# A change to a kernel

A Trainium2 kernel in raw Bass. Each change is traced through the code before it is run; then its result is given, and at the end why.

## The inputs

From the reference program:

~~~python
kernel_name = 'mk_adj_resnorm_d1_adj_r2_be6616'
_drawn_inputs = setup_inputs
def setup_inputs(seed: int=0):
    np.random.seed(seed)
    _w = jnp.asarray
    def _rec_inputs():
        import jax
        import jax.numpy as jnp
        _gk = jax.random.key(seed)
        x = -0.0002928 + 1 * jax.random.normal(jax.random.fold_in(_gk, 1), (8, 1024, 128), jnp.float32)
        _w = (1.0 + jnp.arange(1024, dtype=jnp.float32)) ** (-0.5)
        _w = _w / _w.mean()
        _pij = jnp.clip(0.0078125 * _w[:, None] * _w[None, :], 0.0, 1.0)
        _a = jax.random.uniform(jax.random.fold_in(_gk, 2), (8, 1024, 1024)) < _pij
        adj = _a.astype(jnp.int32)
        return (x, adj)
    x, adj = _rec_inputs()
    def _L0_gnn_setup():
        import jax, jax.numpy as jnp
        import numpy as np
        LEAKY_SLOPE = 0.2
        NEG_INF = -9000000000000000.0
        def _edge_scores(h, a_k):
            e = jnp.einsum('bid,bjd->bij', h * a_k[:, 0], h)
            return jax.nn.leaky_relu(e, negative_slope=LEAKY_SLOPE)
        key = jax.random.key(seed)
        k1, k2, k3, k4, k5, k6 = jax.random.split(key, 6)
        B, N, D = (32, 256, 128)
        hidden = jax.random.normal(k1, (B, N, D), dtype=jnp.float32)
        adj = jax.random.randint(k2, (B, N, N), 0, 5, dtype=jnp.int32)
        a_0 = jax.random.normal(k3, (D, 1), dtype=jnp.float32)
        a_1 = jax.random.normal(k4, (D, 1), dtype=jnp.float32)
        a_2 = jax.random.normal(k5, (D, 1), dtype=jnp.float32)
        a_3 = jax.random.normal(k6, (D, 1), dtype=jnp.float32)
        return {'hidden': hidden, 'adj': adj, 'a_0': a_0, 'a_1': a_1, 'a_2': a_2, 'a_3': a_3}
    _L0_gnn_all = _L0_gnn_setup()
    _L0_gnn_in = {k: v for k, v in _L0_gnn_all.items() if k in ('a_0', 'a_1', 'a_2', 'a_3')}
    del _L0_gnn_all
    return {'x': x, 'adj': adj, 'L0_gnn_a_0': _L0_gnn_in['a_0'], 'L0_gnn_a_1': _L0_gnn_in['a_1'], 'L0_gnn_a_2': _L0_gnn_in['a_2'], 'L0_gnn_a_3': _L0_gnn_in['a_3']}
def setup_inputs(seed=0):
    import zlib
    import numpy as np
    out = dict(_drawn_inputs(seed))
    spreads = {}
    factors = {}
    for name, (base, spread) in spreads.items():
        noise = np.random.default_rng([zlib.crc32(name.encode()), seed]).standard_normal(out[name].shape)
        drawn = base * np.exp(spread * noise) if base else spread * noise
        out[name] = jnp.asarray(drawn.astype(out[name].dtype))
    for name, factor in factors.items():
        out[name] = (out[name] * factor).astype(out[name].dtype)
    return out
~~~

## The kernel

This version passes the check below. Lines that stand in the diff are not repeated here, as marked.

~~~python
from contextlib import ExitStack
import concourse.bass as bass
from concourse import mybir
ALU = mybir.AluOpType
ACT = mybir.ActivationFunctionType
AX = mybir.AxisListType
F32 = mybir.dt.float32
F32R = mybir.dt.float32r
I32 = mybir.dt.int32
P = 128
SLOPE = 0.2
BIG = 2.0 ** 90
EPS = 1e-5
HALF = 512
PERIOD = 16
def gat_residual_norm(nc, x, adj, a_0, a_1, a_2, a_3, out):
    B, N, D = x.shape
    TB = N // P
    T = B * TB
    G = HALF // P
# ... lines 21 to 30 stand in the diff
        def sb(name, shape, dt=F32):
            return ctx.enter_context(nc.sbuf_tensor(name, shape, dt))
        def psum(name, shape):
            return ctx.enter_context(nc.psum_tensor(name, shape, F32))
        def sem(name):
            return ctx.enter_context(nc.semaphore(name))
        adj_sb = sb("adj_sb", [P, RA, N], I32)
        mask = sb("mask", [P, RM, N])
        leaky = sb("leaky", [P, P * TB * (TB + 1) // 2])
        masked = sb("masked", [P, 2, N])
        probs = sb("probs", [P, 2, N])
        probsT = sb("probsT", [P, 2, TB, HALF])
        h_hi = sb("h_hi", [P, 2, N], F32R)
        h_lo = sb("h_lo", [P, 2, N], F32R)
        u_hi = sb("u_hi", [P, 2, N], F32R)
        u_lo = sb("u_lo", [P, 2, N], F32R)
        hT = sb("hT", [P, N])
        uT = sb("uT", [P, N])
        x_turn = sb("x_turn", [P, TB, D])
# ... lines 50 to 56 stand in the diff
        negmax = sb("negmax", [P, PERIOD])
        oldmin = sb("oldmin", [P, 2])
        rowsum = sb("rowsum", [P, PERIOD])
        rinv = sb("rinv", [P, G])
        stats = sb("stats", [P, G, 6])
        moments = sb("moments", [P, 2, G, 2])
        rstd = sb("rstd", [P, G])
        negmean = sb("negmean", [P, G])
        lifted = sb("lifted", [P, TB])
        uniform = sb("uniform", [P, TB])
        uneven = sb("uneven", [P, TB])
        odd = sb("odd", [P, TB])
        warm = sb("warm", [P, 1])
        ones = sb("ones", [P, 1])
        odd_rows = sb("odd_rows", [P, 1])
        verdict = sb("verdict", [1, 1], I32)
        S = psum("S", [P, 2, N])
        turned = psum("turned", [P, 2, HALF])
        mix = psum("mix", [P, HALF])
        aux = psum("aux", [P, HALF])
        adj_loaded = [sem(f"adj_loaded{i}") for i in range(RA // 2)]
        a_loaded = sem("a_loaded")
        x_turn_loaded = sem("x_turn_loaded")
        x_loaded = [sem(f"x_loaded{i}") for i in range(2)]
        stored = sem("stored")
        consts_ready = sem("consts_ready")
        consts_step = sem("consts_step")
        mask_ready = sem("mask_ready")
        xT_ready = sem("xT_ready")
        hT_ready = sem("hT_ready")
        u_ready = sem("u_ready")
        split_part = sem("split_part")
        split_ready = sem("split_ready")
        S_ready = sem("S_ready")
        copied = sem("copied")
        leaky_ready = sem("leaky_ready")
        old_masked = sem("old_masked")
        masked_ready = sem("masked_ready")
        probs_ready = sem("probs_ready")
        turned_ready = sem("turned_ready")
        probsT_ready = sem("probsT_ready")
        mix_step = sem("mix_step")
        mixT_ready = sem("mixT_ready")
        back_ready = sem("back_ready")
        rinv_ready = sem("rinv_ready")
        y_ready = sem("y_ready")
        stats_ready = sem("stats_ready")
# ... lines 104 to 110 stand in the diff
        verdict_ready = sem("verdict_ready")
        dve_turn = sem("dve_turn")
        pool_turn = sem("pool_turn")
        sp_turn = sem("sp_turn")
        g_loaded = sem("g_loaded")
        g_x_loaded = sem("g_x_loaded")
        g_xT_ready = sem("g_xT_ready")
        g_hT_ready = sem("g_hT_ready")
        g_rowsT_ready = sem("g_rowsT_ready")
        g_u_ready = sem("g_u_ready")
        g_S_ready = sem("g_S_ready")
        g_edges_ready = sem("g_edges_ready")
        g_cand_ready = sem("g_cand_ready")
        g_best_ready = sem("g_best_ready")
        g_leaky_ready = sem("g_leaky_ready")
        g_max_ready = sem("g_max_ready")
        g_probs_ready = sem("g_probs_ready")
        g_turned_ready = sem("g_turned_ready")
        g_probsT_ready = sem("g_probsT_ready")
        g_mixed = sem("g_mixed")
        g_rinv_ready = sem("g_rinv_ready")
        g_y_ready = sem("g_y_ready")
        g_stats_ready = sem("g_stats_ready")
        g_moments_ready = sem("g_moments_ready")
        g_norm_step = sem("g_norm_step")
        g_normed_ready = sem("g_normed_ready")
        g_stored = sem("g_stored")
        g_done = sem("g_done")
# ... lines 139 to 145 stand in the diff
            for s in range(0, FIRST):
                step(0, s)
            with eng.Fori(0, (LAST - FIRST) // PERIOD) as r:
                for s in range(FIRST, FIRST + PERIOD):
                    step(r, s)
            for s in range(LAST, END):
                step(0, s)
        def own_turn(eng, r, turns):
            if not isinstance(r, int):
                eng.sem_inc(turns, 1)
        def leaky_cols(J, c0, c1):
            at = P * (TB * J - J * (J - 1) // 2) - P * J
            return leaky[:, at + c0:at + c1]
        out_g = out.rearrange("b (g k p) d -> (b g) p k d", k=G, p=P)
        adj_p = adj.rearrange("b (q k p) n -> (b q) p k n", k=2, p=P)
        x_b = x.rearrange("b (t p) d -> b p t d", p=P)
        R = 4
        g_rows, g_u, g_best = y[:, 1, 0], uT[:, 0:R * P], probs[:, 0]
        g_probsT = probsT[:, 0, :, 0:P]
        out_t = out.rearrange("b (t p) d -> (b t) p d", p=P)
        x_t = x.rearrange("b (t p) d -> (b t) p d", p=P)
        adj_t = adj.rearrange("b (t p) n -> (b t) p n", p=P)
        def general(eng, per_batch, per_tile):
            eng.wait_ge(verdict_ready, 1)
            rows = eng.value_load(verdict[0:1, 0:1])
            with eng.If(rows > 0):
                with eng.Fori(0, B) as b:
                    if per_batch:
                        per_batch(b)
                    with eng.Fori(0, TB) as t:
                        per_tile(b * TB + t)
        block = ctx.enter_context(nc.Block())
        @block.sync
        def _(sp):
            sp.dma_start(x_turn[:], x_b[0]).then_inc(x_turn_loaded, 16)
            sp.dma_start(adj_sb[:, 0:2, :], adj_p[0]).then_inc(adj_loaded[0], 16)
# ... lines 182 to 215 stand in the diff
                sp.dma_start(x_sb[:, 0], x_b[b]).then_inc(g_x_loaded, 16)
            def tile(n):
                sp.wait_ge(g_done, n + 1)
                sp.sem_inc(g_turn["sp"], 1)
                sp.dma_start(adj_sb[:, 0], adj_t[n]).then_inc(g_loaded, 16)
# ... lines 221 to 227 stand in the diff
            general(sp, load_x, tile)
        @block.gpsimd
        def _(pool):
            nc.gpsimd.memset(ident[:], 0.0).then_inc(consts_step, 1)
            nc.gpsimd.memset(minus_half[:], -0.5)
            nc.gpsimd.memset(ones[:], 1.0)
            nc.gpsimd.memset(odd[:], 0.0)
            pool.wait_ge(consts_step, 1)
            nc.gpsimd.affine_select(out=ident[:], in_=ident[:], compare_op=ALU.not_equal, fill=1.0, base=0,
                                    pattern=[[-1, P]], channel_multiplier=1).then_inc(consts_ready, 1)
            def make_mask(r, t):
                pool.wait_ge(adj_loaded[t // 2 % (RA // 2)], due(r, 16 * PERIOD // RA, 16 * (t // RA + 1)))
                if t >= RM:
                    pool.wait_ge(masked_ready, due(r, PERIOD, t - RM + 1))
                own_turn(pool, r, pool_turn)
                nc.gpsimd.tensor_scalar(mask[:, t % RM], adj_sb[:, t % RA], -1.0, BIG, ALU.add, ALU.mult) \
                    .then_inc(mask_ready, 1)
            def split_high(r, n):
                pool.wait_ge(hT_ready, due(r, 2 * BATCHES, 2 * n + 2))
                own_turn(pool, r, pool_turn)
                b = n % 2
                nc.gpsimd.tensor_scalar(h_hi[:, b], hT[:], 1.0, 0.0, ALU.mult, ALU.add).then_inc(split_part, 1)
                nc.gpsimd.tensor_scalar(u_hi[:, b], hT[:], a_sb[:, 0:1], 0.0, ALU.mult, ALU.add).then_inc(split_part, 1)
                nc.gpsimd.tensor_scalar(uT[:], hT[:], a_sb[:, 0:1], 0.0, ALU.mult, ALU.add).then_inc(u_ready, 1)
            def split_low_h(r, n):
                pool.wait_ge(split_part, due(r, 2 * BATCHES, 2 * n + 1))
                nc.gpsimd.tensor_tensor(h_lo[:, n % 2], hT[:], h_hi[:, n % 2].bitcast(F32), ALU.subtract) \
                    .then_inc(split_ready, 1)
            def split_low_u(r, n):
                pool.wait_ge(split_part, due(r, 2 * BATCHES, 2 * n + 2))
                pool.wait_ge(u_ready, due(r, BATCHES, n + 1))
                nc.gpsimd.tensor_tensor(u_lo[:, n % 2], uT[:], u_hi[:, n % 2].bitcast(F32), ALU.subtract) \
# ... lines 260 to 277 stand in the diff
            split_high(0, 0)
            split_low_h(0, 0)
            split_low_u(0, 0)
            make_mask(0, 0)
            make_mask(0, 1)
            def step(r, s):
                n = s // TB + 1
                if s + 2 < T:
                    make_mask(r, s + 2)
                if n < B and s % TB == 3:
                    split_high(r, n)
                if n < B and s % TB == 4:
# ... lines 290 to 298 stand in the diff
                pool.wait_ge(g_done, n + 1)
                pool.sem_inc(g_turn["pool"], 1)
                nc.gpsimd.tensor_scalar(negmean[:, 0:1], moments[:, 0, 0, 0:1], -1.0, 0.0, ALU.mult, ALU.add) \
                    .then_inc(g_norm_step, 1)
                nc.gpsimd.tensor_scalar(rstd[:, 0:1], moments[:, 0, 0, 1:2], EPS, 1.0, ALU.add, ALU.mult) \
                    .then_inc(g_norm_step, 1)
                pool.wait_ge(g_norm_step, n * 3 + 2)
                nc.gpsimd.tensor_tensor(rstd[:, 0:1], rstd[:, 0:1], minus_half[:, 0:1], ALU.pow) \
# ... lines 307 to 313 stand in the diff
        def _(pe):
# ... lines 315 to 326 stand in the diff
                if J == 0:
                    pe.wait_ge(split_ready, due(r, 2 * BATCHES, 2 * (t // TB) + 2))
                if t >= 2:
                    pe.wait_ge(leaky_ready, due(r, PERIOD, t - 1))
                    if (t - 2) % TB:
                        pe.wait_ge(old_masked, due(r, OLD * BATCHES, OLD * ((t - 2) // TB) + (t - 2) % TB))
                pieces = [(max(J * P, c), c + HALF) for c in (0, HALF) if J * P < c + HALF]
                rows = slice(J * P, (J + 1) * P)
                for n, (u, h) in enumerate([(u_lo, h_hi), (u_hi, h_lo), (u_hi, h_hi)]):
                    for c0, c1 in pieces:
                        mm = nc.tensor.matmul(S[:, slot, c0:c1], u[:, b, rows], h[:, b, c0:c1],
                                              start=(n == 0), stop=(n == 2))
                for K in range(J):
                    if K == J - 1:
                        pe.wait_ge(leaky_ready, due(r, PERIOD, t))
                    mm = nc.tensor.transpose(S[:, slot, K * P:(K + 1) * P],
                                             leaky_cols(K, J * P, (J + 1) * P), ident[:])
# ... lines 344 to 349 stand in the diff
                    for k in range(G):
                        j = half * G + k
                        mm = nc.tensor.transpose(turned[:, half, k * P:(k + 1) * P],
                                                 probs[:, t % 2, j * P:(j + 1) * P], ident[:])
                    mm.then_inc(turned_ready, 1)
            def mix_part(r, g, q):
                b = g // 2 % 2
# ... lines 357 to 372 stand in the diff
            pe.wait_ge(consts_ready, 1)
            turn_x(0, 0, 0)
            turn_x(0, 0, 1)
            def step(r, s):
# ... lines 377 to 392 stand in the diff
            def turn_batch(b):
                pe.wait_ge(g_x_loaded, b * 16 + 16)
                for half in range(2):
                    if half:
                        pe.wait_ge(g_hT_ready, b * 2 + 1)
                    for k in range(G):
                        mm = nc.tensor.transpose(aux[:, k * P:(k + 1) * P], x_sb[:, 0, half * G + k], ident[:])
                    mm.then_inc(g_xT_ready, 1)
                pe.wait_ge(g_hT_ready, b * 2 + 2)
                pe.sem_inc(g_turn["pe"], 1)
            def tile(n):
                pe.wait_ge(g_loaded, n * 32 + 32)
                nc.tensor.transpose(turned[:, 0, 0:P], g_rows, ident[:]).then_inc(g_rowsT_ready, 1)
                pe.wait_ge(g_u_ready, n + 1)
                for k in range(R):
                    if k >= 2:
                        pe.wait_ge(g_cand_ready, n * R + k - 1)
                    for c in (0, HALF):
                        mm = nc.tensor.matmul(S[:, k % 2, c:c + HALF], g_u[:, k * P:(k + 1) * P], hT[:, c:c + HALF],
                                              start=True, stop=True)
                    mm.then_inc(g_S_ready, 1)
                pe.wait_ge(g_probs_ready, n + 1)
                for j in range(TB):
                    mm = nc.tensor.transpose(turned[:, j // G, j % G * P:(j % G + 1) * P],
                                             probs[:, 1, j * P:(j + 1) * P], ident[:])
                mm.then_inc(g_turned_ready, 1)
                pe.wait_ge(g_probsT_ready, n + 1)
                for j in range(TB):
                    mm = nc.tensor.matmul(mix[:, 0:D], g_probsT[:, j], x_sb[:, 0, j], start=(j == 0), stop=(j == TB - 1))
                mm.then_inc(g_mixed, 1)
            general(pe, turn_batch, tile)
        @block.scalar
        def _(act):
            act.wait_ge(consts_ready, 1)
            nc.scalar.activation(warm[:], ident[:, 0:1], ACT.Exp)
            def copy_x(r, n, half):
# ... lines 429 to 435 stand in the diff
                nc.scalar.copy(leaky_cols(J, J * P, N), S[:, t % 2, J * P:N]).then_inc(copied, 1)
            def exp(r, t):
                act.wait_ge(masked_ready, due(r, PERIOD, t + 1))
                if t >= 2:
                    act.wait_ge(turned_ready, due(r, 2 * PERIOD, 2 * (t - 1)))
                c = t % PERIOD
                nc.scalar.activation(probs[:, t % 2], masked[:, t % 2], ACT.Exp, bias=negmax[:, c:c + 1],
                                     scale=-1.0, accum_out=rowsum[:, c:c + 1]).then_inc(probs_ready, 1)
            def copy_turned(r, t, half):
                g, k = t // G, t % G
                act.wait_ge(turned_ready, due(r, 2 * PERIOD, 2 * t + 1 + half))
                if g >= 2 and k == 0 and half == 0:
                    act.wait_ge(mix_step, due(r, PERIOD, G * (g - 1)))
                nc.scalar.copy(probsT[:, g % 2, half * G:(half + 1) * G, k * P:(k + 1) * P],
# ... lines 450 to 473 stand in the diff
                    act.wait_ge(g_xT_ready, b * 2 + 1 + half)
                    nc.scalar.copy(hT[:, half * HALF:(half + 1) * HALF], aux[:]).then_inc(g_hT_ready, 1)
            def tile(n):
                act.wait_ge(g_max_ready, n + 1)
                nc.scalar.activation(probs[:, 1], g_best, ACT.Exp, bias=negmax[:, 0:1],
                                     accum_out=rowsum[:, 0:1]).then_inc(g_probs_ready, 1)
                act.wait_ge(g_turned_ready, n + 1)
                nc.scalar.copy(g_probsT, turned[:].rearrange("p h (j i) -> p (h j) i", j=G)).then_inc(g_probsT_ready, 1)
# ... lines 482 to 528 stand in the diff
                nc.vector.tensor_scalar(lifted[:], most, -BIG / 2, None, ALU.is_lt)
                nc.vector.tensor_scalar(uniform[:], sums, float(N), None, ALU.is_equal).then_inc(odd_step, 1)
                dve.wait_ge(odd_step, due(r, 4 * BATCHES, 4 * n + 1))
                nc.vector.scalar_tensor_tensor(out=uneven[:], in0=most, scalar=BIG / 2, in1=uniform[:],
                                               op0=ALU.is_gt, op1=ALU.is_gt).then_inc(odd_step, 1)
                dve.wait_ge(odd_step, due(r, 4 * BATCHES, 4 * n + 2))
                nc.vector.tensor_tensor(odd[:], odd[:], lifted[:], ALU.max).then_inc(odd_step, 1)
# ... lines 536 to 549 stand in the diff
            dve.wait_ge(counted, 1)
            nc.vector.tensor_copy(verdict[:], aux[0:1, 0:1]).then_inc(verdict_ready, 1)
            def tile(n):
                dve.wait_ge(g_rowsT_ready, n + 1)
                for k in range(R):
                    ins = nc.vector.tensor_scalar(g_u[:, k * P:(k + 1) * P], turned[:, 0, 0:P], a_sb[:, k:k + 1],
                                                  None, ALU.mult)
                ins.then_inc(g_u_ready, 1)
                for k in range(R):
                    if k:
                        dve.wait_ge(g_cand_ready, n * R + k)
                    nc.vector.tensor_scalar(mask[:, 0], adj_sb[:, 0], float(k + 1), -1.0, ALU.is_equal, ALU.add) \
                        .then_inc(g_edges_ready, 1)
                    dve.wait_ge(g_edges_ready, n * R + k + 1)
                    dve.wait_ge(g_S_ready, n * R + k + 1)
                    if k >= 2:
                        dve.wait_ge(g_best_ready, n * (R - 1) + k - 1)
                    nc.vector.scalar_tensor_tensor(out=masked[:, 0] if k else g_best, in0=mask[:, 0], scalar=BIG,
                                                   in1=S[:, k % 2], op0=ALU.mult, op1=ALU.add).then_inc(g_cand_ready, 1)
                    if k:
                        dve.wait_ge(g_cand_ready, n * R + k + 1)
                        nc.vector.tensor_tensor(g_best, g_best, masked[:, 0], ALU.max).then_inc(g_best_ready, 1)
                dve.wait_ge(g_best_ready, n * (R - 1) + R - 1)
                nc.vector.scalar_tensor_tensor(out=g_best, in0=g_best, scalar=SLOPE, in1=g_best,
                                               op0=ALU.mult, op1=ALU.max).then_inc(g_leaky_ready, 1)
                dve.wait_ge(g_leaky_ready, n + 1)
                nc.vector.tensor_reduce(negmax[:, 0:1], g_best, AX.X, ALU.max, negate=True).then_inc(g_max_ready, 1)
                dve.wait_ge(g_mixed, n + 1)
                nc.vector.reciprocal(rinv[:, 0:1], rowsum[:, 0:1]).then_inc(g_rinv_ready, 1)
                dve.wait_ge(g_rinv_ready, n + 1)
                nc.vector.scalar_tensor_tensor(out=y[:, 0, 0], in0=mix[:, 0:D], scalar=rinv[:, 0:1], in1=g_rows,
                                               op0=ALU.mult, op1=ALU.add).then_inc(g_y_ready, 1)
                dve.wait_ge(g_y_ready, n + 1)
                nc.vector.bn_stats(stats[:, 0], y[:, 0, 0]).then_inc(g_stats_ready, 1)
                dve.wait_ge(g_stats_ready, n + 1)
                dve.sem_inc(g_turn["dve"], 1)
                nc.vector.bn_aggr(moments[:, 0, 0], stats[:, 0]).then_inc(g_moments_ready, 1)
            general(dve, None, tile)
_INS=['x','adj','L0_gnn_a_0','L0_gnn_a_1','L0_gnn_a_2','L0_gnn_a_3']
def kernel(**inputs):
    import numpy as _np
    import concourse.bacc as _bacc
    from concourse import mybir as _mybir
    from concourse.bass_utils import run_bass_kernel_spmd as _run
    nc = _bacc.Bacc("TRN2", target_bir_lowering=False, num_devices=1)
    arrays, args = {}, []
    for name in _INS:
        a = _np.ascontiguousarray(inputs[name])
        arrays[f"in_{name}_dram"] = a
        args.append(nc.dram_tensor(f"in_{name}_dram", a.shape, _mybir.dt.from_np(a.dtype), kind="ExternalInput").ap())
    args.append(nc.dram_tensor("out_0_dram", (8,1024,128), _mybir.dt.float32, kind="ExternalOutput").ap())
    gat_residual_norm(nc, *args)
    r = _run(nc, [arrays], core_ids=[0])
    return r.results[0]["out_0_dram"]
~~~

## The check

Each version is built for the chip and then run in the instruction-level simulator with its race detector on. The run must end, and the outputs must be finite and agree with the reference within bounds. A version can fail by a data race, a semaphore race, a deadlock, NaN or inf, wrong values, a read of memory that it has not written, or a refusal by the build. The simulator fills memory that was never written with NaN and refuses most reads of bytes that still belong to an earlier tile.

## Change 1, to the kernel above

~~~diff
--- before.py
+++ after.py
@@ -21,10 +21,11 @@
     NG = T // G
     BATCHES, GROUPS = PERIOD // TB, PERIOD // G
     assert D == P and N == 2 * HALF and T % PERIOD == 0 and PERIOD == 2 * TB
-    FIRST = TB
-    LAST = T - TB
-    MIX, BACK = 6, 11
-    END = G * (NG - 1) + BACK + 1
+    FIRST = PERIOD
+    LAST = T - PERIOD
+    TURN, REST = 2, 11
+    MIX, BACK, NORM, STORE = 6, 11, 15, 17
+    END = G * (NG - 1) + STORE + 1
     OLD = TB - 1
     RA, RM = 8, 4
     with ExitStack() as ctx:
@@ -50,7 +51,7 @@
         x_sb = sb("x_sb", [P, 2, TB, D])
         mixT = sb("mixT", [P, HALF])
         y = sb("y", [P, 2, G, D])
-        normed = sb("normed", [P, 2, G, D])
+        normed = sb("normed", [P, G, D])
         ident = sb("ident", [P, P])
         a_sb = sb("a_sb", [P, 4])
         minus_half = sb("minus_half", [P, G])
@@ -104,7 +105,6 @@
         moments_ready = sem("moments_ready")
         norm_step = sem("norm_step")
         normed_ready = sem("normed_ready")
-        normed_free = sem("normed_free")
         odd_step = sem("odd_step")
         odd_ready = sem("odd_ready")
         counted = sem("counted")
@@ -139,7 +139,6 @@
         g_turn = {e: sem(f"g_turn_{e}") for e in ("sp", "pool", "dve", "pe")}
         def due(r, per_period, count):
             return count if isinstance(r, int) else r * per_period + count
-        START = 2
         def index(r, per_period, n):
             return n if isinstance(r, int) else r * per_period + n
         def steps(eng, step):
@@ -182,34 +181,36 @@
             for k, a in enumerate((a_0, a_1, a_2, a_3)):
                 sp.dma_start(a_sb[:, k:k + 1], a).then_inc(a_loaded, 16)
             sp.dma_start(x_sb[:, 0], x_b[0]).then_inc(x_loaded[0], 16)
-            for q in range(1, RA // 2):
+            sp.dma_start(adj_sb[:, 2:4, :], adj_p[1]).then_inc(adj_loaded[1], 16)
+            sp.wait_ge(xT_ready, 2)
+            sp.dma_start(x_turn[:], x_b[1]).then_inc(x_turn_loaded, 16)
+            sp.dma_start(x_sb[:, 1], x_b[1]).then_inc(x_loaded[1], 16)
+            for q in range(2, RA // 2):
                 sp.dma_start(adj_sb[:, 2 * q:2 * q + 2, :], adj_p[q]).then_inc(adj_loaded[q], 16)
             def step(r, s):
-                n = s // TB + 1
-                if s % TB == 0 and n < B:
-                    sp.wait_ge(xT_ready, due(r, 2 * BATCHES, 2 * n))
-                    own_turn(sp, r, sp_turn)
-                    sp.dma_start(x_turn[:], x_b[index(r, BATCHES, n)]).then_inc(x_turn_loaded, 16)
                 if s % 2 == 0 and s + RA < T:
                     sp.wait_ge(mask_ready, due(r, PERIOD, s + 2))
                     own_turn(sp, r, sp_turn)
                     q = (s + RA) // 2
                     sp.dma_start(adj_sb[:, s % RA:s % RA + 2, :], adj_p[index(r, PERIOD // 2, q)]) \
                         .then_inc(adj_loaded[q % (RA // 2)], 16)
-                if s % TB == TB - 1 and n < B:
-                    if s > TB:
-                        sp.wait_ge(y_ready, due(r, GROUPS, START + 2 * (n - 1)))
-                        own_turn(sp, r, sp_turn)
+                n = s // TB + 2
+                if s % TB == TB - 3 and n < B:
+                    sp.wait_ge(xT_ready, due(r, 2 * BATCHES, 2 * n))
+                    own_turn(sp, r, sp_turn)
+                    sp.dma_start(x_turn[:], x_b[index(r, BATCHES, n)]).then_inc(x_turn_loaded, 16)
+                n = s // TB
+                if s % TB == 3 and 2 <= n < B:
+                    sp.wait_ge(y_ready, due(r, PERIOD, TB * (n - 1)))
+                    own_turn(sp, r, sp_turn)
                     sp.dma_start(x_sb[:, n % 2], x_b[index(r, BATCHES, n)]).then_inc(x_loaded[n % 2], 16)
-                g = (s - BACK) // G
-                if (s - BACK) % G == 0 and g >= 0:
-                    sp.wait_ge(normed_ready, due(r, GROUPS, START + g + 1))
+                g, at = divmod(s - STORE, G)
+                if at == 0 and g >= 0:
+                    sp.wait_ge(normed_ready, due(r, GROUPS, g + 1))
                     own_turn(sp, r, sp_turn)
-                    sp.dma_start(out_g[index(r, GROUPS, g)], normed[:, g % 2]).then_inc(stored, 16)
-                    sp.wait_ge(stored, due(r, 16 * GROUPS, 16 * (g + 1)))
-                    sp.sem_inc(normed_free, 1)
-            sp.sem_inc(normed_free, START)
+                    sp.dma_start(out_g[index(r, GROUPS, g)], normed[:]).then_inc(stored, 16)
             steps(sp, step)
+            sp.wait_ge(stored, 16 * NG)
             def load_x(b):
                 sp.wait_ge(g_done, b * TB + 1)
                 sp.sem_inc(g_turn["sp"], 1)
@@ -221,7 +222,7 @@
                 sp.dma_start(g_rows, x_t[n]).then_inc(g_loaded, 16)
                 sp.wait_ge(g_normed_ready, n + 1)
                 sp.sem_inc(g_turn["sp"], 1)
-                sp.dma_start(out_t[n], normed[:, 0, 0]).then_inc(g_stored, 16)
+                sp.dma_start(out_t[n], normed[:, 0]).then_inc(g_stored, 16)
                 sp.wait_ge(g_stored, n * 16 + 16)
                 sp.sem_inc(g_done, 1)
             sp.sem_inc(g_done, 1)
@@ -260,18 +261,20 @@
                     .then_inc(split_ready, 1)
             def norm(r, g):
                 b = g % 2
-                pool.wait_ge(moments_ready, due(r, GROUPS, g + 1))
-                pool.wait_ge(normed_ready, due(r, GROUPS, START + g))
+                pool.wait_ge(moments_ready, due(r, PERIOD, G * (g + 1)))
+                if g >= 1:
+                    pool.wait_ge(normed_ready, due(r, GROUPS, g))
                 own_turn(pool, r, pool_turn)
                 nc.gpsimd.tensor_scalar(negmean[:], moments[:, b, :, 0], -1.0, 0.0, ALU.mult, ALU.add).then_inc(norm_step, 1)
                 nc.gpsimd.tensor_scalar(rstd[:], moments[:, b, :, 1], EPS, 1.0, ALU.add, ALU.mult).then_inc(norm_step, 1)
                 pool.wait_ge(norm_step, due(r, 3 * GROUPS, 3 * g + 2))
                 nc.gpsimd.tensor_tensor(rstd[:], rstd[:], minus_half[:], ALU.pow).then_inc(norm_step, 1)
                 pool.wait_ge(norm_step, due(r, 3 * GROUPS, 3 * g + 3))
-                pool.wait_ge(normed_free, due(r, GROUPS, START + g - 1))
+                if g >= 1:
+                    pool.wait_ge(stored, due(r, 16 * GROUPS, 16 * g))
                 own_turn(pool, r, pool_turn)
                 for k in range(G):
-                    ins = nc.gpsimd.tensor_scalar(normed[:, b, k], y[:, b, k], negmean[:, k:k + 1],
+                    ins = nc.gpsimd.tensor_scalar(normed[:, k], y[:, b, k], negmean[:, k:k + 1],
                                                   rstd[:, k:k + 1], ALU.add, ALU.mult)
                 ins.then_inc(normed_ready, 1)
             pool.wait_ge(a_loaded, 64)
@@ -290,9 +293,8 @@
                     split_low_h(r, n)
                 if n < B and s % TB == 5:
                     split_low_u(r, n)
-                if (s - BACK) % G == 0 and s >= BACK:
-                    norm(r, (s - BACK) // G)
-            pool.sem_inc(normed_ready, START)
+                if (s - NORM) % G == 0 and s >= NORM:
+                    norm(r, (s - NORM) // G)
             steps(pool, step)
             def tile(n):
                 pool.wait_ge(g_moments_ready, n + 1)
@@ -307,7 +309,7 @@
                     .then_inc(g_norm_step, 1)
                 pool.wait_ge(g_norm_step, n * 3 + 3)
                 pool.sem_inc(g_turn["pool"], 1)
-                nc.gpsimd.tensor_scalar(normed[:, 0, 0], y[:, 0, 0], negmean[:, 0:1], rstd[:, 0:1],
+                nc.gpsimd.tensor_scalar(normed[:, 0], y[:, 0, 0], negmean[:, 0:1], rstd[:, 0:1],
                                         ALU.add, ALU.mult).then_inc(g_normed_ready, 1)
             general(pool, None, tile)
         @block.tensor
@@ -315,12 +317,12 @@
             def turn_x(r, n, half):
                 if half == 0:
                     pe.wait_ge(x_turn_loaded, due(r, 16 * BATCHES, 16 * (n + 1)))
-                    if n >= 2:
-                        pe.wait_ge(y_ready, due(r, GROUPS, START + 2 * n - 4))
-                else:
-                    pe.wait_ge(hT_ready, due(r, 2 * BATCHES, 2 * n + 1))
+                if n >= 1:
+                    pe.wait_ge(probsT_ready, due(r, 2 * PERIOD, 2 * (TB * (n - 1) + half)))
+                elif half == 1:
+                    pe.wait_ge(hT_ready, 1)
                 for k in range(G):
-                    mm = nc.tensor.transpose(aux[:, k * P:(k + 1) * P], x_turn[:, half * G + k, :], ident[:])
+                    mm = nc.tensor.transpose(turned[:, 0, k * P:(k + 1) * P], x_turn[:, half * G + k, :], ident[:])
                 mm.then_inc(xT_ready, 1)
             def scores(r, t):
                 J, b, slot = t % TB, t // TB % 2, t % 2
@@ -344,6 +346,9 @@
                 mm.then_inc(S_ready, 1)
             def turn(r, t):
                 pe.wait_ge(probs_ready, due(r, PERIOD, t + 1))
+                n = (t + TURN - 1) // TB + 1
+                if (t + TURN - 1) % TB in (1, 2) and n < B:
+                    pe.wait_ge(hT_ready, due(r, 2 * BATCHES, 2 * n + (t + TURN - 1) % TB))
                 for half in range(2):
                     if t >= 1:
                         pe.wait_ge(probsT_ready, due(r, 2 * PERIOD, 2 * t - 1 + half))
@@ -357,16 +362,16 @@
                 if q == 0:
                     pe.wait_ge(probsT_ready, due(r, 2 * PERIOD, 2 * G * (g + 1)))
                     pe.wait_ge(x_loaded[b], due(r, 16, 16 * (g // 4 + 1)))
-                    pe.wait_ge(mixT_ready, due(r, GROUPS, START + g))
+                    if g >= 1:
+                        pe.wait_ge(mixT_ready, due(r, GROUPS, g))
                 for j in (2 * q, 2 * q + 1):
                     mm = nc.tensor.matmul(mix[:], x_sb[:, b, j, :], probsT[:, g % 2, j, :],
                                           start=(j == 0), stop=(j == TB - 1))
                 mm.then_inc(mix_step, 1)
             def back(r, g):
-                pe.wait_ge(mixT_ready, due(r, GROUPS, START + g + 1))
-                if g % 2 == 0 and g // 2 + 2 < B:
-                    pe.wait_ge(hT_ready, due(r, 2 * BATCHES, 2 * (g // 2 + 3)))
-                pe.wait_ge(y_ready, due(r, GROUPS, START + g))
+                pe.wait_ge(mixT_ready, due(r, GROUPS, g + 1))
+                if g >= 1:
+                    pe.wait_ge(y_ready, due(r, PERIOD, G * g))
                 for k in range(G):
                     mm = nc.tensor.transpose(aux[:, k * P:(k + 1) * P], mixT[:, k * P:(k + 1) * P], ident[:])
                 mm.then_inc(back_ready, 1)
@@ -377,16 +382,16 @@
                 n = s // TB + 1
                 if s < T:
                     scores(r, s)
+                g, at = divmod(s - BACK, G)
+                if at == 0 and 0 <= g < NG:
+                    back(r, g)
+                if 0 <= s - TURN < T:
+                    turn(r, s - TURN)
                 if n < B and s % TB in (1, 2):
                     turn_x(r, n, s % TB - 1)
-                if (s - BACK) % G == 0 and s >= BACK:
-                    back(r, (s - BACK) // G)
-                if 0 <= s - 2 < T:
-                    turn(r, s - 2)
                 g, q = divmod(s - MIX, G)
                 if 0 <= g < NG:
                     mix_part(r, g, q)
-            pe.sem_inc(back_ready, START)
             steps(pe, step)
             pe.wait_ge(odd_ready, 1)
             nc.tensor.matmul(aux[0:1, 0:1], odd_rows[:], ones[:], start=True, stop=True).then_inc(counted, 1)
@@ -429,7 +434,7 @@
                 act.wait_ge(xT_ready, due(r, 2 * BATCHES, 2 * n + 1 + half))
                 if half == 0 and n >= 1:
                     act.wait_ge(split_ready, due(r, 2 * BATCHES, 2 * n))
-                nc.scalar.copy(hT[:, half * HALF:(half + 1) * HALF], aux[:]).then_inc(hT_ready, 1)
+                nc.scalar.copy(hT[:, half * HALF:(half + 1) * HALF], turned[:, 0]).then_inc(hT_ready, 1)
             def copy_scores(r, t):
                 J = t % TB
                 act.wait_ge(S_ready, due(r, PERIOD, t + 1))
@@ -450,24 +455,25 @@
                                turned[:, half].rearrange("p (j i) -> p j i", j=G)).then_inc(probsT_ready, 1)
             def copy_mix(r, g):
                 act.wait_ge(mix_step, due(r, PERIOD, G * (g + 1)))
-                act.wait_ge(back_ready, due(r, GROUPS, START + g))
+                if g >= 1:
+                    act.wait_ge(back_ready, due(r, GROUPS, g))
                 nc.scalar.copy(mixT[:], mix[:]).then_inc(mixT_ready, 1)
             copy_x(0, 0, 0)
             copy_x(0, 0, 1)
             def step(r, s):
                 n = s // TB + 1
-                if (s - BACK + 1) % G == 0 and s >= BACK - 1:
-                    copy_mix(r, (s - BACK + 1) // G)
+                g, at = divmod(s - MIX - G, G)
+                if at == 0 and 0 <= g < NG:
+                    copy_mix(r, g)
                 if s < T:
                     copy_scores(r, s)
                 if 0 <= s - 1 < T:
                     exp(r, s - 1)
+                if 0 <= s - TURN < T:
+                    copy_turned(r, s - TURN, 0)
+                    copy_turned(r, s - TURN, 1)
                 if n < B and s % TB in (1, 2):
                     copy_x(r, n, s % TB - 1)
-                if 0 <= s - 2 < T:
-                    copy_turned(r, s - 2, 0)
-                    copy_turned(r, s - 2, 1)
-            act.sem_inc(mixT_ready, START)
             steps(act, step)
             def copy_batch(b):
                 for half in range(2):
@@ -482,47 +488,58 @@
             general(act, copy_batch, tile)
         @block.vector
         def _(dve):
-            def mask_scores(r, t):
-                J, slot, c = t % TB, t % 2, t % PERIOD
-                new, old = slice(J * P, N), slice(0, J * P)
+            def leak(r, t):
+                J = t % TB
+                kept = leaky_cols(J, J * P, N)
                 dve.wait_ge(copied, due(r, PERIOD, t + 1))
-                kept = leaky_cols(J, J * P, N)
-                nc.vector.scalar_tensor_tensor(out=kept, in0=S[:, slot, new], scalar=SLOPE, in1=kept,
+                nc.vector.scalar_tensor_tensor(out=kept, in0=S[:, t % 2, J * P:N], scalar=SLOPE, in1=kept,
                                                op0=ALU.mult, op1=ALU.max).then_inc(leaky_ready, 1)
+            def mask_old(r, t):
+                J, slot = t % TB, t % 2
                 dve.wait_ge(mask_ready, due(r, PERIOD, t + 1))
                 if t >= 2:
                     dve.wait_ge(probs_ready, due(r, PERIOD, t - 1))
                 own_turn(dve, r, dve_turn)
                 if J:
+                    old = slice(0, J * P)
                     nc.vector.tensor_tensor_reduce(masked[:, slot, old], S[:, slot, old], mask[:, t % RM, old],
                                                    -1.0, 3e38, ALU.add, ALU.min, oldmin[:, slot:slot + 1]) \
                         .then_inc(old_masked, 1)
+            def mask_new(r, t):
+                J, slot, c = t % TB, t % 2, t % PERIOD
+                new = slice(J * P, N)
+                dve.wait_ge(leaky_ready, due(r, PERIOD, t + 1))
+                if J:
                     dve.wait_ge(old_masked, due(r, OLD * BATCHES, OLD * (t // TB) + J))
-                dve.wait_ge(leaky_ready, due(r, PERIOD, t + 1))
                 own_turn(dve, r, dve_turn)
-                nc.vector.tensor_tensor_reduce(masked[:, slot, new], kept, mask[:, t % RM, new], -1.0,
-                                               oldmin[:, slot:slot + 1] if J else 3e38,
+                nc.vector.tensor_tensor_reduce(masked[:, slot, new], leaky_cols(J, J * P, N), mask[:, t % RM, new],
+                                               -1.0, oldmin[:, slot:slot + 1] if J else 3e38,
                                                ALU.add, ALU.min, negmax[:, c:c + 1]).then_inc(masked_ready, 1)
-            def residual(r, g):
-                b, xb, c = g % 2, g // 2 % 2, g * G % PERIOD
+            def invert(r, g):
+                c = g * G % PERIOD
+                if g >= 1:
+                    dve.wait_ge(y_ready, due(r, PERIOD, G * g))
+                dve.wait_ge(probs_ready, due(r, PERIOD, G * (g + 1)))
                 nc.vector.reciprocal(rinv[:], rowsum[:, c:c + G]).then_inc(rinv_ready, 1)
-                dve.wait_ge(rinv_ready, due(r, GROUPS, g + 1))
-                dve.wait_ge(back_ready, due(r, GROUPS, START + g + 1))
-                dve.wait_ge(normed_ready, due(r, GROUPS, START + g - 1))
-                for k in range(G):
-                    ins = nc.vector.scalar_tensor_tensor(out=y[:, b, k], in0=aux[:, k * P:(k + 1) * P],
-                                                         scalar=rinv[:, k:k + 1], in1=x_sb[:, xb, G * (g % 2) + k],
-                                                         op0=ALU.mult, op1=ALU.add)
-                ins.then_inc(y_ready, 1)
-                dve.wait_ge(y_ready, due(r, GROUPS, START + g + 1))
-                for k in range(G):
-                    ins = nc.vector.bn_stats(stats[:, k], y[:, b, k])
-                ins.then_inc(stats_ready, 1)
-                dve.wait_ge(stats_ready, due(r, GROUPS, g + 1))
+            def residual(r, t):
+                g, k = divmod(t, G)
+                if k == 0:
+                    dve.wait_ge(rinv_ready, due(r, GROUPS, g + 1))
+                    dve.wait_ge(back_ready, due(r, GROUPS, g + 1))
+                    if g >= 2:
+                        dve.wait_ge(normed_ready, due(r, GROUPS, g - 1))
+                nc.vector.scalar_tensor_tensor(out=y[:, g % 2, k], in0=aux[:, k * P:(k + 1) * P],
+                                               scalar=rinv[:, k:k + 1], in1=x_sb[:, t // TB % 2, t % TB],
+                                               op0=ALU.mult, op1=ALU.add).then_inc(y_ready, 1)
+            def gather_stats(r, t):
+                g, k = divmod(t, G)
+                dve.wait_ge(y_ready, due(r, PERIOD, t + 1))
+                nc.vector.bn_stats(stats[:, k], y[:, g % 2, k]).then_inc(stats_ready, 1)
+            def find_moments(r, t):
+                g, k = divmod(t, G)
+                dve.wait_ge(stats_ready, due(r, PERIOD, t + 1))
                 own_turn(dve, r, dve_turn)
-                for k in range(G):
-                    ins = nc.vector.bn_aggr(moments[:, b, k], stats[:, k])
-                ins.then_inc(moments_ready, 1)
+                nc.vector.bn_aggr(moments[:, g % 2, k], stats[:, k]).then_inc(moments_ready, 1)
             def check_batch(r, n):
                 c = n * TB % PERIOD
                 most, sums = negmax[:, c:c + TB], rowsum[:, c:c + TB]
@@ -536,14 +553,24 @@
                 dve.wait_ge(odd_step, due(r, 4 * BATCHES, 4 * n + 3))
                 nc.vector.tensor_tensor(odd[:], odd[:], uneven[:], ALU.max).then_inc(odd_step, 1)
             def step(r, s):
+                rest = s - REST if 0 <= s - REST < T else None
                 if s < T:
-                    mask_scores(r, s)
-                if (s - BACK) % G == 0 and s >= BACK:
-                    residual(r, (s - BACK) // G)
+                    leak(r, s)
+                if rest is not None and rest % G == 0:
+                    invert(r, rest // G)
+                if s < T:
+                    mask_old(r, s)
+                if rest is not None:
+                    residual(r, rest)
+                if s < T:
+                    mask_new(r, s)
+                if rest is not None:
+                    gather_stats(r, rest)
                 if s % TB == 2 and s > TB:
                     dve.wait_ge(probs_ready, due(r, PERIOD, s - 2))
                     check_batch(r, s // TB - 1)
-            dve.sem_inc(y_ready, START)
+                if rest is not None:
+                    find_moments(r, rest)
             steps(dve, step)
             dve.wait_ge(odd_step, 4 * B)
             nc.vector.reduce_max(odd_rows[:], odd[:], AX.X).then_inc(odd_ready, 1)
~~~

### Trace

1. Hunks in order.
 - Constants: FIRST=16, LAST=48, TURN=2, REST=11, NORM=15, STORE=17, END=78.
 - `normed` loses a buffer. `normed_free` and START go.
 - SP: prologue loads x_b[1]; x_turn, x_sb and store schedules move; `stored` is awaited at the end.
 - Pool: `norm` waits on per-tile `moments_ready` and on `stored`.
 - PE: `turn_x` writes `turned[:, 0]` instead of `aux`; `turn` gains an `hT_ready` wait; `back` and `mix_part` lose START offsets; step order changes.
 - ACT: `copy_x` reads `turned[:, 0]`; `copy_mix` stays at step 4g+10.
 - DVE: mask and residual split into `leak`, `mask_old`, `mask_new`, `invert`, `residual`, `gather_stats`, `find_moments`; `y_ready`, `stats_ready`, `moments_ready` count tiles.

2. Loop bounds. T=64, so prologue steps are 0..15, the runtime loop has r=0,1 over s=16..31, and the tail is 48..77. Guards are evaluated on s=16..31 but must hold for 32..47. `s + RA < T` gives at most 55. The x_turn guard has n=7 at real step 45. For `g >= 1`: norm in the loop starts at s=19, g=1; back at 19 has g=2. For `g >= 2`: residual at s=16 is tile 5, and its next k==0 is tile 8, g=2. All guards are constant over the body. Last store: 77−17=60, g=15; last norm is s=75. END covers both.

3. `turned[:, 0]` is now shared. Can `turn_x` overwrite data ACT is still copying? At n=1, half 0, s=1 the wait is `probsT_ready` ≥ 0, which is empty, while `copy_x(0,0,1)` reads that bank. But `scores(0)` on PE earlier waited `split_ready` 2, and the pool's split waited `hT_ready` 2. So that copy is complete. At half 1, s=2, the wait is 2, both copies of tile 0. At n=3, s=17, it is 2·16=32, all copies through tile 15, whose `turn(15)` stands just before. Ordered.

4. Can `turn` overwrite x data before `copy_x`? For t=0, t+1=1, n=1: waits `hT_ready` 3, the half-0 copy. For t=1: waits 4. For t=16: n=3, waits 7. For t=56, n=8 is outside the guard and no `turn_x` happened. Between halves of one batch, `turn` itself carries the wait. Bank 0 is never met by PE and ACT together.

5. Could these waits cycle? ACT's step runs `copy_mix`, `copy_scores(s)`, `exp(s-1)`, `copy_turned(s-2)`, then `copy_x`; PE's runs `scores(s)`, `back`, `turn(s-2)`, `turn_x`, `mix_part`. `turn_x` needs `copy_turned` of the same step, which needs that `turn` and `scores(s)`, both earlier on PE. `exp(s-1)` needs DVE step s−1, whose residual may need `back` of PE step s−1. Every edge goes backward.

6. `aux` now belongs to `back` and `residual`. `back(g)` at 4g+11 waits `y_ready` 4g; tile 4g−1's residual increments it at DVE step 4g+10. With g=1: PE step 15 waits 4, from DVE step 14. Residual k==0 waits `back_ready` g+1. The final count matmul waits `odd_ready`, behind all residuals on DVE. No writer meets a reader in that bank.

7. `mix` and `mixT`. `mix_part` q=0 at 4g+6 waits `mixT_ready` g, from `copy_mix(g-1)` at ACT step 4g+6, first in its step. `copy_mix(g)` waits `mix_step` 4(g+1) (PE 4g+9) and `back_ready` g (PE 4g+7). `probsT` reuse: `copy_turned` of tile 4g at 4g+2 waits `mix_step` 4(g−1), reached at PE 4g+1. The removed initial increments are matched by the `g >= 1` guards.

8. One `normed` buffer: does the pool overwrite it during the store? `norm(1)` at s=19 waits `stored` 16, issued at SP step 17, and `norm(4)` waits 64. Store g waits `normed_ready` g+1, which follows `stored` 16g, so one store is in flight and partial increments of two DMAs cannot mix. The Trainium skill's DMA page asks for the full 16, which these multiples are. SP ends at 256=16·16.

9. `y` and `moments`. Residual g writes `y[:, g%2]` after `normed_ready` g−1, so norm(g−2) is finished; g=2 at s=19 needs pool step 15. Norm(1) at pool step 19 needs `moments_ready` 8, DVE step 18, which needs mask 18, made at pool step 16. No cycle. `moments` follows the same wait.

10. Same-engine DVE reads: `residual` waits `rinv_ready`, `bn_stats` waits `y_ready` t+1, `bn_aggr` waits `stats_ready` t+1. `invert(g)` waits `y_ready` 4g before replacing `rinv`, and `probs_ready` 4(g+1) before reading `rowsum`. The `stats` rewrite four tiles later is a write after a read; the skill's VectorE page says the next operation starts only after the pipe empties (unless unheld), and the intervening `leaky_ready` and `y_ready` waits on later DVE work separate them. `rowsum` column c is rewritten by `exp` t+16, behind `masked_ready` from DVE steps after `invert` and `check_batch`.

11. Split masking. `mask_old` reads S after `leak` waited `copied`, which follows `S_ready`. `mask_new` waits `leaky_ready` t+1 and, for J>0, `old_masked`; its `masked` slot is free by `mask_old`'s `probs_ready` t−1. For J=0 `mask_old` still does the mask wait. PE refills S for t+2 after both sems.

12. x loads. x_turn at s=5, n=2 waits `xT_ready` 4 (PE step 2); used at step 9. x_sb[0] reload at s=19 waits `y_ready` 8 (DVE step 18), after its mix readers too; first use is s=22. s=27 waits 16, reached at DVE step 26. `x_loaded` gets 16 per two batches, matching `due(r, 16, ...)`. The last, s=59, n=7, serves g=14 at s=62.

13. Names: every START and `normed_free` use printed is replaced, and general's `normed[:, 0]` is [P, D]. SBUF shrinks; PSUM stays 4+2+1+1=8 banks.

14. No fault found. The riskiest new access is `turn_x` into `turned[:, 0]`, closed by `pe.wait_ge(hT_ready, ...)` in `turn` and by `split_ready` in `scores(0)`. Remaining doubt is how the detector treats the `own_turn` increments, whose purpose the printed lines do not state. The forecast is a pass.

Verdict before the run: it passes the check (chance of passing: 82 in 100).

### Result

The version deadlocked.

~~~text
DeadlockException: Deadlock detected!
simulate(): machine quiescent with 17 timeline(s) still parked — deadlock:
  The program has branches, so an instruction said to be still to come may never run.
  Core 0: DVE is stuck at I-4040 (TensorScalarPtr, kernel.py:546): probs_ready (Sem122) is 64 and must be >= 72. Everything found on this core that adds to it has run; ACT I-3082 (Activation, kernel.py:447) is the
~~~

## Trying a fix

The message puts DVE at kernel.py:546, the `lifted` operation that opens `check_batch`, with `probs_ready` at 64 and 72 needed; its ACT part is cut off. `exp` runs once for each of T = 64 tiles, so 64 is final. In DVE's `step`, `if s % TB == 2 and s > TB:` has no upper bound. With the old END of 72 its last hit was s = 66, which waits for 64 and checks batch 7. The line `END = G * (NG - 1) + STORE + 1` makes END 78, so s = 74 asks for `s - 2` = 72 and checks a batch 8 that does not exist. The repair must stop after batch B - 1. Bounding this guard does so and keeps END, which the last norm at 75 and store at 77 need.

~~~diff
--- before.py
+++ after.py
@@ -567,5 +567,5 @@
                 if rest is not None:
                     gather_stats(r, rest)
-                if s % TB == 2 and s > TB:
+                if s % TB == 2 and TB < s < T + TB:
                     dve.wait_ge(probs_ready, due(r, PERIOD, s - 2))
                     check_batch(r, s // TB - 1)
~~~

The check now runs at s = 10, 18 and so on to 66: eight batches, giving the 32 that `dve.wait_ge(odd_step, 4 * B)` expects. DVE then reaches `find_moments` for tile 63, which frees the last norm and store. The new bound is true throughout the runtime loop. The other printed guards hold up to s = 77: `n < B`, `s < T`, `g < NG`, and the norm and store arithmetic ends at g = 15. No memory is added. A race in the last steps that the stop hid remains possible. Chance of passing: 88 in 100.

The patched version passed the check.

The pass confirms the unbounded check guard as the cause, and shows no fault hidden behind the stop; the patched version was not run on a chip. The patch cures the fault. It drops only the check at s = 74, where there was no batch to check, so it gives up no part of the change. The rest of that step still runs.

## Why change 1 failed

The rule that decides the case follows from the code: a wait must not ask for more than all the increments that will ever run. Before the change the guard had no upper bound either; the end of the step range protected it, because `steps` stopped at 71, short of the next step with `s % TB == 2`. A chip would hang as well (not run): the Trainium skill's page on debugging hangs lists unsatisfiable semaphore waits as a cause.

The trace in hindsight. Step 2 stopped short: its "Guards are evaluated on s=16..31 but must hold for 32..47" and "END covers both" are true as written, but they are not enough. It had END=78 but tested only the runtime loop, the last norm and the last store. It did not put the new tail steps 72..77 into every engine's guards, and the DVE's `if s % TB == 2 and s > TB:` stands as printed context in the last DVE hunk.

Step 10 named `check_batch` only for `rowsum` columns. Step 5's "Every edge goes backward" answers only whether the waits cycle: this wait also points backward, to tile 71's `exp` at ACT step 72, but that `exp` does not exist. Step 6's "behind all residuals on DVE" is right about order, yet in the failing version `odd_ready` is never reached. Step 14's "No fault found" fell with these. The semaphore counts recounted in steps 3, 4, 6 to 9 and 12 hold, and the patched version passed with them unchanged.

To carry over. When a change lengthens a pipelined step range, put each added tail step into every guard of every engine, including unchanged ones without an upper bound, and compare each wait with the total increments that can ever run.
